# A change to a kernel

A Trainium2 kernel in raw Bass. Each change is traced through the code before it is run; then its result is given, and at the end why.

## The inputs

The reference program's inputs, by name, type and shape:

~~~text
L0_attn_inputs: float32 [8, 512, 128]
L0_attn_wq0: float32 [128, 128]
L0_attn_wq1: float32 [128, 128]
L0_attn_wk0: float32 [128, 128]
L0_attn_wk1: float32 [128, 128]
L0_attn_wv: float32 [128, 128]
L0_attn_wo: float32 [128, 128]
L0_attn_l0: float32 [8]
L0_attn_l1: float32 [8]
L0_attn_l2: float32 [8]
L0_attn_l3: float32 [8]
L0_attn_ln_w: float32 [16, 8]
L0_attn_ln_b: float32 [16, 8]
L0_ffn_gate_w: float32 [128, 4]
L0_ffn_gate_b: float32 [4]
L0_ffn_sw1: float32 [2, 128, 512]
L0_ffn_sb1: float32 [2, 512]
L0_ffn_sw2: float32 [2, 512, 128]
L0_ffn_sb2: float32 [2, 128]
L0_ffn_rw1: float32 [4, 128, 512]
L0_ffn_rb1: float32 [4, 512]
L0_ffn_rw2: float32 [4, 512, 128]
L0_ffn_rb2: float32 [4, 128]
L1_attn_Wq: float32 [128, 128]
L1_attn_bq: float32 [128]
L1_attn_Wk: float32 [128, 128]
L1_attn_bk: float32 [128]
L1_attn_Wv: float32 [128, 128]
L1_attn_bv: float32 [128]
L1_attn_Wo: float32 [128, 128]
L1_attn_bo: float32 [128]
L1_ffn_router_w: float32 [64, 128]
L1_ffn_correction_bias: float32 [64]
L1_ffn_up_w: float32 [64, 128, 64]
L1_ffn_down_w: float32 [64, 64, 128]
L1_ffn_shared_up_w: float32 [128, 256]
L1_ffn_shared_down_w: float32 [256, 128]
L2_attn_ln_w: float32 [128]
L2_attn_ln_b: float32 [128]
L2_attn_Wq: float32 [128, 128]
L2_attn_Wk: float32 [128, 128]
L2_attn_Wv: float32 [128, 256]
L2_attn_conv_q: float32 [128, 4]
L2_attn_conv_k: float32 [128, 4]
L2_attn_conv_v: float32 [256, 4]
L2_attn_Wb: float32 [128, 4]
L2_attn_Wa: float32 [128, 4]
L2_attn_A_log: float32 [4]
L2_attn_dt_bias: float32 [4]
L2_attn_Wg: float32 [128, 256]
L2_attn_norm_w: float32 [64]
L2_attn_Wo: float32 [256, 128]
L2_ffn_gate_w: float32 [128, 8]
L2_ffn_gate_b: float32 [8]
L2_ffn_w1: float32 [8, 128, 512]
L2_ffn_b1: float32 [8, 512]
L2_ffn_w2: float32 [8, 512, 128]
L2_ffn_b2: float32 [8, 128]
L3_attn_Wq: float32 [128, 1024]
L3_attn_Wk: float32 [128, 1024]
L3_attn_Wv: float32 [128, 1024]
L3_attn_Wo: float32 [1024, 128]
L3_attn_bo: float32 [128]
L3_attn_rel_pos_bias: float32 [16, 128]
L3_ffn_w_gate: int32 [384, 128]
L3_ffn_w_up: int32 [384, 128]
L3_ffn_w_down: int32 [128, 384]
~~~

## The kernel

This version passes the check below. Parts that the changes do not touch are left out, as marked.

~~~python
from contextlib import ExitStack, contextmanager
import numpy as np
import concourse.bass as bass
from concourse import mybir
P = 128
D = 128
B, T = 8, 512
NT = B * T // P
QT = T // P
EPS = 1e-5
ALU = mybir.AluOpType
ACT = mybir.ActivationFunctionType
AX = mybir.AxisListType
# ... lines 14 to 21 left out
    def ps(self, name, shape, dt=F32):
        return self.ctx.enter_context(self.nc.psum_tensor(f"{self.name}_{name}", shape, dt))
    def sem(self, name):
        s = self.ctx.enter_context(self.nc.semaphore(f"{self.name}_{name}"))
        self.sems.append(s)
        return s
# ... lines 28 to 46 left out
        self.eng, self.sem, self.per, self.k = eng, sem, per, 0
# ... lines 48 to 59 left out
def norm_phase(nc, R, name, combine, second=None, store=None):
    with phase(nc, name) as p:
# ... lines 62 to 71 left out
        pT = p.ps("pT", [P, 2, T])
# ... lines 73 to 78 left out
        s_pT = p.sem("pT")
        s_xT = p.sem("xT")
        with nc.Block() as block:
# ... lines 82 to 92 left out
            def _(act):
                def body(i, first, last):
# ... lines 95 to 101 left out
                    for u in range(2):
                        n = i * 2 + u
                        for v in range(NV):
                            act.wait_ge(s_pT, scaled(act, n, NV, v + 1))
                            if v == 0:
                                nc.scalar.activation(R.xnT[:, bass.ds(n * T, T)], pT[:, (v + u * NV) % 2], ACT.Copy).then_inc(s_xT, 1)
                            else:
                                nc.scalar.activation(R.xn2T[:, bass.ds(n * T, T)], pT[:, (v + u * NV) % 2], ACT.Identity,
                                                     bias=second[1], scale=second[0]).then_inc(s_xT, 1)
                run_bodies(act, B // 2, body)
            @block.tensor
            def _(pe):
                def body(i, first, last):
                    for u in range(2):
                        n = i * 2 + u
                        for v in range(NV):
# ... lines 118 to 120 left out
                            for j in range(QT):
                                ins = nc.tensor.transpose(pT[:, (v + u * NV) % 2, j * P:(j + 1) * P],
                                                          (xm if v else xn)[:, u, j], R.ident[:, :])
# ... lines 124 to 126 left out
            def _(dve):
                c = Chain(dve, s_dve, per)
                def body(i, first, last):
                    for u in range(2):
# ... lines 131 to 140 left out
                        for v in range(NV):
                            dve.drain()
                            for j in range(QT):
                                src = R.x[:, bass.ds(n * QT + j, 1), :].rearrange("p a d -> p (a d)") if v == 0 else xn[:, u, j]
                                nc.vector.bn_stats(stats[:, u, j], src)
# ... lines 146 to 150 left out
                            dst = xm if v else xn
                            if v == 0:
                                src = xb
                                if not first:
                                    dve.wait_ge(s_pT, scaled(dve, i, 2 * NV))
                            else:
                                src = xn[:, u]
                            c.link(nc.vector.tensor_tensor(dst[:, u], src, mv[:, u, :, 0:1].broadcast_to([P, QT, D]), ALU.subtract))
                            dve.wait_ge(s_rs, scaled(dve, n, NV, v + 1))
                            nc.vector.tensor_tensor(dst[:, u], dst[:, u], rs[:, u].rearrange("p (a o) -> p a o", o=1).broadcast_to([P, QT, D]),
                                                    ALU.mult).then_inc(s_xn, 1)
                            if v == 0 and (store is not None or second):
                                dve.wait_ge(s_xn, scaled(dve, n, NV, v + 1))
                            if v == 0 and store is not None:
                                dve.nop(nofuse=True)
                                nc.vector.tensor_copy(store[:, bass.ds(n * QT, QT), :], xn[:, u])
# ... lines 167 to 182 left out
NH, DH = 16, 8
STACK = 9 * DH
def project_phase(nc, R, name, wqk, bqk, wv, bv, parts, vtok, qscale=None, mean=None):
    M2 = len(wqk)
    with phase(nc, name) as p:
# ... lines 188 to 193 left out
        ps = p.ps("ps", [P, 2, T])
# ... lines 195 to 200 left out
        s_split = p.sem("split")
# ... lines 202 to 221 left out
        with nc.Block() as block:
            @block.sync
            def _(sp):
# ... lines 225 to 233 left out
                with sp.Fori(0, NBODY) as i:
                    at = At(sp, i)
                    for g in range(2 * M2):
                        u, m = divmod(g, M2)
                        sp.wait_ge(s_split, at(2 * M2, g + 1))
                        for k in range(3):
                            dst = parts[m % 2, bass.ds((i * 2 + u) * NH, NH), m // 2, 2 - k if m % 2 else k, :, :]
                            sp.dma_start(dst, part[:, g % 4, k]).then_inc(s_put[g % 4], 16)
# ... lines 242 to 244 left out
            def _(pe):
                pe.wait_ge(s_w, 16 * nw)
                def body(i, first, last):
                    at = At(pe, i)
                    for u in range(2):
# ... lines 250 to 261 left out
                        for j in range(QT):
                            ins = nc.tensor.transpose(pvt[:, u, j * P:(j + 1) * P], vT[:, u, j * P:(j + 1) * P], R.ident[:, :])
# ... lines 264 to 274 left out
            def _(act):
                act.wait_ge(s_w, 16 * nw)
                def body(i, first, last):
                    at = At(act, i)
                    for u in range(2):
                        for m in range(M2):
# ... lines 281 to 290 left out
                            for dst in (full[:, g % 2], part[:, g % 4, 0]):
                                ins = nc.scalar.activation(dst, ps[:, g % 2], ACT.Identity, bias=bias[:, m:m + 1],
                                                           scale=qsc[:, 0:1] if qscale is not None and m % 2 == 0 else 1.0)
# ... lines 294 to 299 left out
                        nc.scalar.activation(vtok[:, bass.ds((i * 2 + u) * NH, NH), :, :DH],
                                             pvt[:, u].rearrange("p (q h d) -> p h q d", q=QT, h=NH), ACT.Copy).then_inc(s_v, 1)
                        if mean is not None:
                            act.wait_ge(s_mean, at(2, u + 1))
                            nc.scalar.activation(mean["sum"][:, bass.ds((i * 2 + u) * QT, QT), :], pm[:, u, :QT * NH].rearrange("p (q h) -> p q h", h=NH), ACT.Copy).then_inc(s_mcp, 1)
                run_bodies(act, NBODY, body)
            @block.vector
            def _(dve):
                dve.wait_ge(s_w, 16 * nw)
                def body(i, first, last):
                    at = At(dve, i)
                    for u in range(2):
                        for m in range(M2):
# ... lines 313 to 319 left out
                            if mean is not None and m == 1:
                                nc.vector.reduce_sum(kbar[:, u], x, AX.X)
# ... lines 322 to 325 left out
                                nc.vector.tensor_scalar(kblk[:, u], hmask[:, :], kbar[:, u], None, ALU.mult).then_inc(s_kblk, 1)
                            nc.vector.tensor_copy(pt[:, 1], r1)
                            dve.drain()
                            nc.vector.tensor_tensor(pt[:, 2], r1, pt[:, 1], ALU.subtract).then_inc(s_split, 1)
                run_bodies(dve, NBODY, body)
RUNS = ((0, 0, 3), (0, 1, 2), (0, 2, 1), (1, 0, 2), (2, 0, 1))
def attend_phase(nc, R, name, maps, parts, ext, gain, vtok, heads, masks=None, lamb=None, negmax=None):
    N = B * NH
    UN = 4
    GH = UN // maps
    NG = N // GH
    NB = 4
    causal = masks is not None
    NX = 4 if causal else 0
# ... lines 340 to 345 stand in the diff
        ex = p.sb("ex", [NX + 3, 2, T])
        exb = p.sb("exb", [NX + 3, 2, T], BF16)
        mx = p.sb("mx", [P, NB, IT])
        m0 = p.sb("m0", [IT, 3, P])
        mp = p.sb("mp", [IT, 2, 3, P], BF16)
        E = p.sb("E", [P, 2, UN, T])
        vs = p.sb("vs", [P, 2, GH, QT, DV])
        gs = p.sb("gs", [P, 2, GH])
        gains = p.sb("gains", [P, N])
        oT = p.sb("oT", [P, 2, T])
        rz = p.sb("rz", [P, QT, UN])
        o1 = p.sb("o1", [P, GH, QT, DH])
        if causal:
# ... lines 359 to 368 stand in the diff
        s_p1 = p.sem("p1")
        s_mx = p.sem("mx")
        s_mt = p.sem("mt")
        s_mp = p.sem("mp")
        s_p2 = p.sem("p2")
        s_e = p.sem("e")
        s_pv = p.sem("pv")
        s_oT = p.sem("oT")
# ... lines 377 to 387 stand in the diff
                sp.dma_start(ex[:, :, :], ext).then_inc(s_c, 16)
                sp.dma_start(gains[:, :], gain).then_inc(s_c, 16)
                if causal:
                    sp.dma_start(mk[:, :, :], masks).then_inc(s_c, 16)
                sp.wait_ge(s_cb, 1)
                src = exb[:, 0:1].broadcast_to([NX + 3, NB * UN, T])
                sp.dma_start(qs[STACK:, :, :, :].rearrange("r b x t -> r (b x) t"), src).then_inc(s_ce, 16)
                src = exb[:, 1:2].broadcast_to([NX + 3, NB * UN, T])
                sp.dma_start(ks[STACK:, :, :, :].rearrange("r b x t -> r (b x) t"), src).then_inc(s_ce, 16)
# ... lines 397 to 403 stand in the diff
                        for dst, side, f in ((qs, 0, a), (ks, 1, b)):
                            src = parts[side, bass.ds((i * NB + h) * GH, GH), :, f:f + many, :, :].rearrange("n m k d t -> (k d) (n m) t")
                            sp.dma_start(dst[rows, u], src).then_inc(s_in[u], 16)
                        row += many * DH
                def maxima(at, h):
                    sp.wait_ge(s_mp, of(at, 1, h, 1))
                    for k in range(3):
                        dst = qs[K1 + k:K1 + k + 1, h % NB].rearrange("r x (j q) -> r (x j) q", q=P)
                        sp.dma_start(dst, mp[:, h % 2, k]).then_inc(s_mr[h % NB], 16)
                def body(i, first, last):
                    at = At(sp, i)
                    if first:
                        load(at, i, 0, True)
# ... lines 417 to 426 left out
            def _(pool):
                pool.wait_ge(s_c, 48 if causal else 32)
                nc.gpsimd.memset(vtok[:, :, :, DH:], 1.0)
                pool.drain()
                def body(i, first, last):
                    at = At(pool, i)
                    for g in range(NB):
                        if not (first and g < 2):
                            pool.wait_ge(s_pv, of(at, QT, g - 2, QT))
                        n = bass.ds((i * NB + g) * GH, GH)
                        nc.gpsimd.tensor_copy(gs[:, g % 2], gains[:, n])
                        nc.gpsimd.tensor_copy(vs[:, g % 2], vtok[:, n, :, :]).then_inc(s_vs, 1)
                run_bodies(pool, COUNT, body)
            @block.tensor
            def _(pe):
# ... lines 442 to 542 stand in the diff
                run_bodies(act, COUNT, body)
# ... lines 544 to 564 stand in the diff
                        ins = V.tensor_copy(mp[:, h % 2, k // 2], m0[:, k // 2])
                        if k == 5:
                            ins.then_inc(s_mp, 1)
# ... lines 568 to 574 stand in the diff
                    dve.drain()
                    if k == 0:
                        dve.wait_ge(s_tr, of(at, 1, g, 1))
                        V.reciprocal(rz[:, :, :].rearrange("p j x -> p x j"), res[:, :, :, DH])
                    elif k == 1 and maps == 1:
                        V.tensor_tensor(dst, res[:, :, :, :DH], inv.broadcast_to(shape), ALU.mult).then_inc(s_st, 1)
                    elif k == 1:
                        for x in range(GH):
                            V.scalar_tensor_tensor(out=o1[:, x], in0=res[:, 2 * x + 1, :, :DH], scalar=lamb[:, 0:1],
                                                   in1=inv[:, 2 * x + 1].broadcast_to(shape[:1] + shape[2:]), op0=ALU.mult, op1=ALU.mult)
                        V.tensor_tensor(dst, res[:, 0::2, :, :DH], inv[:, 0::2].broadcast_to(shape), ALU.mult)
                    elif maps == 2:
                        V.tensor_tensor(dst, dst, o1[:, :, :, :], ALU.add).then_inc(s_st, 1)
# ... lines 588 to 607 stand in the diff
                run_bodies(dve, COUNT, body)
def outproj_phase(nc, R, name, heads, wo, bo=None, ln=None, mask=None):
    with phase(nc, name) as p:
        hb = p.sb("hb", [P, 2, QT, NH * DH])
        hT = p.sb("hT", [P, 2, T])
        w = p.sb("w", [P, D])
        bt = p.sb("bt", [P, QT, D])
        lw = p.sb("lw", [P, 2, QT, NH * DH])
        eps = p.sb("eps", [P, 1])
        mu = p.sb("mu", [P, 2, QT * NH])
        var = p.sb("var", [P, 2, QT * NH])
        rs = p.sb("rs", [P, 2, QT * NH])
        sq = p.sb("sq", [P, 2, QT, NH * DH])
        pT = p.ps("pT", [P, 2, T])
# ... lines 622 to 631 left out
        wide = lambda a: a.rearrange("p (g o) -> p g o", o=1).broadcast_to([P, QT * NH, DH])
        with nc.Block() as block:
# ... lines 634 to 642 left out
            def _(dve):
# ... lines 644 to 646 left out
                def body(i, first, last):
                    at = At(dve, i)
                    for u in range(2):
# ... lines 650 to 654 left out
                        src = heads[:, bass.ds(n * NH * QT, NH * QT), :]
                        if ln is not None:
                            src = src.rearrange("p (h q) d -> p q h d", q=QT)
                            nc.vector.tensor_copy(h.rearrange("p q (h d) -> p q h d", d=DH), src)
                            dve.drain()
                            nc.vector.reduce_sum(mu[:, u], grp(h), AX.X)
# ... lines 661 to 667 left out
                            nc.vector.reduce_sum(var[:, u], grp(sq[:, u]), AX.X)
# ... lines 669 to 678 left out
                        else:
                            for q in range(QT):
                                m = mask[:, q, bass.ds(n * NH, NH)].rearrange("p (h o) -> p h o", o=1).broadcast_to([P, NH, DH])
                                s4 = src.rearrange("p (h q) d -> p h q d", q=QT)[:, :, q, :]
                                ins = nc.vector.tensor_tensor(h[:, q].rearrange("p (h d) -> p h d", d=DH), s4, m, ALU.mult)
                            ins.then_inc(s_h, 1)
                    for u in range(2):
                        n = i * 2 + u
                        dve.wait_ge(s_y, at(2, u + 1))
                        dst = R.s[:, bass.ds(n * QT, QT), :]
                        if bo is not None:
                            nc.vector.tensor_tensor(dst, pY[:, u], bt[:, :, :], ALU.add).then_inc(s_out, 1)
                        else:
                            dve.nop(nofuse=True)
                            nc.vector.tensor_copy(dst, pY[:, u]).then_inc(s_out, 1)
                run_bodies(dve, NBODY, body)
            @block.scalar
            def _(act):
                if ln is not None:
                    act.wait_ge(s_eps, 1)
                def body(i, first, last):
                    at = At(act, i)
                    for u in range(2):
# ... lines 702 to 707 left out
                        nc.scalar.activation(hT[:, u], pT[:, u], ACT.Copy).then_inc(s_hT, 1)
                run_bodies(act, NBODY, body)
            @block.tensor
            def _(pe):
                pe.wait_ge(s_w, 16 * NW)
                def body(i, first, last):
                    at = At(pe, i)
                    for u in range(2):
# ... lines 716 to 718 left out
                        for q in range(QT):
                            ins = nc.tensor.transpose(pT[:, u, q * P:(q + 1) * P], hb[:, u, q], R.ident[:, :])
# ... lines 721 to 728 left out
def lambda_phase(nc, t, lam):
    with phase(nc, "lam") as p:
# ... lines 731 to 734 left out
        s_in, s_dot, s_e = p.sem("in"), p.sem("dot"), p.sem("e")
        with nc.Block() as block:
# ... lines 737 to 741 left out
            def _(dve):
# ... lines 743 to 745 left out
                nc.vector.reduce_sum(dot[:, :], pr[:, :, :], AX.X).then_inc(s_dot, 1)
                dve.wait_ge(s_e, 1)
# ... lines 748 to 751 left out
            def _(act):
                act.wait_ge(s_dot, 1)
                nc.scalar.activation(e[:, :], dot[:, :], ACT.Exp).then_inc(s_e, 1)
def layer0_attention(nc, R, t):
    with ExitStack() as ctx:
# ... lines 757 to 760 left out
        parts = nc.dram_tensor("parts0", (2, B * NH, 2, 3, DH, T), BF16).ap()
# ... lines 762 to 766 left out
def logits_phase(nc, R, name, gw, gb, NE, lg, xT=None):
    xT = R.xnT if xT is None else xT
    with phase(nc, name) as p:
# ... lines 770 to 776 left out
        with nc.Block() as block:
# ... lines 778 to 782 left out
            def _(pe):
                pe.wait_ge(s_w, 32)
                def body(i, first, last):
# ... lines 786 to 790 left out
                    for u in range(2):
# ... lines 792 to 795 left out
                        for q in range(QT):
                            ins = nc.tensor.transpose(pt[:, u, q * NE:(q + 1) * NE], lT[:, u, q * P:(q + 1) * P], R.ident[:NE, :NE])
# ... lines 798 to 800 left out
            def _(act):
                act.wait_ge(s_w, 32)
                def body(i, first, last):
# ... lines 804 to 809 left out
                    for u in range(2):
                        act.wait_ge(s_t, at(2, u + 1))
                        nc.scalar.activation(lg[:, bass.ds((i * 2 + u) * QT, QT), :],
                                             pt[:, u, :QT * NE].rearrange("p (q e) -> p q e", e=NE), ACT.Copy).then_inc(s_lg, 1)
                run_bodies(act, NBODY, body)
def top2_phase(nc, R, name, lg, NE, lower, wts, normalise, capacity=None, constants=None):
    with phase(nc, name) as p:
        mx = p.sb("mx", [P, NT, 1])
# ... lines 818 to 833 left out
        with nc.Block() as block:
# ... lines 835 to 841 left out
            def _(act):
                act.wait_ge(s_sub, 1)
                nc.scalar.activation(pr[:, :, :], pr[:, :, :], ACT.Exp).then_inc(s_exp, 1)
# ... lines 845 to 853 left out
            def _(dve):
# ... lines 855 to 857 left out
                nc.vector.tensor_tensor(pr[:, :, :], lg[:, :, :], wide(mx[:, :, :]), ALU.subtract).then_inc(s_sub, 1)
# ... lines 859 to 890 left out
def turn_weights_phase(nc, R, name, wts, NE, wT, b2=None):
    with phase(nc, name) as p:
# ... lines 893 to 897 left out
        s_b, s_st, s_t, s_wt, s_f, s_out = p.sem("b"), p.sem("st"), p.sem("t"), p.sem("wt"), p.sem("f"), p.sem("out")
        NBODY = B // 2
        with nc.Block() as block:
# ... lines 901 to 905 left out
            def _(dve):
                if b2 is None:
                    nc.vector.memset(R.f[:, :, :], 0.0)
                def body(i, first, last):
                    at = At(dve, i)
                    for u in range(2):
# ... lines 912 to 915 left out
                        nc.vector.tensor_copy(st[:, u], wts[:, bass.ds(n * QT, QT), :]).then_inc(s_st, 1)
# ... lines 917 to 924 left out
            def _(act):
                def body(i, first, last):
                    at = At(act, i)
                    for u in range(2):
                        act.wait_ge(s_t, at(2, u + 1))
                        if b2 is not None:
                            if not first:
                                act.wait_ge(s_f, at(2, u - 1))
                            nc.scalar.activation(wt[:, u], pt[:NE, u], ACT.Copy).then_inc(s_wt, 1)
                        else:
                            nc.scalar.activation(wT[:NE, bass.ds((i * 2 + u) * T, T)], pt[:NE, u], ACT.Copy).then_inc(s_wt, 1)
                run_bodies(act, NBODY, body)
            @block.tensor
            def _(pe):
                if b2 is not None:
                    pe.wait_ge(s_b, 16)
                def body(i, first, last):
                    at = At(pe, i)
                    for u in range(2):
                        pe.wait_ge(s_st, at(2, u + 1))
# ... lines 945 to 958 left out
def experts_phase(nc, R, name, NE, w1, b1, w2, wts, U=4):
    with phase(nc, name) as p:
# ... lines 961 to 969 left out
        s_w = [p.sem("w0"), p.sem("w1")]
# ... lines 971 to 976 left out
        IT = 2 * B
        with nc.Block() as block:
            @block.sync
            def _(sp):
                sp.dma_start(bb[:, :, :], b1).then_inc(s_b, 16)
                def body(i, first, last):
                    at = At(sp, i)
                    for v in range(2):
# ... lines 985 to 987 left out
                        sp.dma_start(a1[:, v].rearrange("p u f -> p (u f)"), w1[bass.ds(e, 1), :, :].rearrange("o p f -> (o p) f")).then_inc(s_w[v], 16)
# ... lines 989 to 1071 left out
def pick_phase(nc, R, name, negmax, total, count, mask):
    with phase(nc, name) as p:
        N = B * NH
        GONE = -3.0e38
        sp_ = p.sb("sp", [P, QT, N])
# ... lines 1077 to 1079 left out
        pT = p.ps("pT", [P, T])
        pM = p.ps("pM", [P, T])
        s_sp, s_t, s_mk, s_m = p.sem("sp"), p.sem("t"), p.sem("mk"), p.sem("m")
        scale = DH ** -0.5
# ... lines 1084 to 1118 left out
def layer1_attention(nc, R, t):
    with ExitStack() as ctx:
# ... lines 1121 to 1126 left out
        parts = nc.dram_tensor("parts1", (2, B * NH, 1, 3, DH, T), BF16).ap()
# ... lines 1128 to 1132 left out
def route_phase(nc, R, name, lg, cbias, comb):
    NE, G, M = 64, 8, 8
    CH = 8
    with phase(nc, name) as p:
# ... lines 1137 to 1144 left out
        gs = p.sb("gs", [P, CH, G])
# ... lines 1146 to 1212 left out
def pairs_phase(nc, R, name, NPAIR, w1, w2, sel, cA, cB):
    NC = cB.shape[0]
    with phase(nc, name) as p:
# ... lines 1216 to 1223 left out
        s_w = [p.sem("w0"), p.sem("w1")]
# ... lines 1225 to 1232 left out
        IT = 2 * B
        with nc.Block() as block:
            @block.sync
            def _(sp):
                def body(i, first, last):
                    at = At(sp, i)
                    for v in range(2):
# ... lines 1240 to 1242 left out
                        for k, src in enumerate((w1, w2, sel)):
                            dst = a[:, v, k] if k < 2 else a[:, v, 2:].rearrange("p k f -> p (k f)")
                            sp.dma_start(dst, src[bass.ds(e, 1), :, :].rearrange("o p f -> (o p) f")).then_inc(s_w[v], 16)
# ... lines 1246 to 1375 left out
        IT = 2 * U
# ... lines 1377 to 1442 left out
def layer3_attention(nc, R, t):
    PAIRS, DW = 8, 64
    IR = 2 * QT
# ... lines 1446 to 1452 left out
    with phase(nc, "att3") as p:
# ... lines 1454 to 1460 left out
        S = p.sb("S", [P, RING, T])
        nm = p.sb("nm", [P, 2, IR])
        E = p.sb("E", [P, IR, T])
# ... lines 1464 to 1466 left out
        oT = p.sb("oT", [P, T])
        bo = p.sb("bo", [P, QT * D])
        pA = p.ps("pA", [P, T])
        pS = p.ps("pS", [P, 2, 2, T])
        pT = p.ps("pT", [P, 2, T])
        pO = p.ps("pO", [P, T])
        s_c = p.sem("c")
        s_z = p.sem("z")
        s_w = [p.sem("w0"), p.sem("w1")]
# ... lines 1476 to 1479 left out
        s_mx = p.sem("mx")
        s_e = p.sem("e")
# ... lines 1482 to 1491 left out
        def split(r):
            return r // IR % 2, r % 2, r % IR // 2
# ... lines 1494 to 1497 left out
        with nc.Block() as block:
            @block.sync
            def _(sp):
# ... lines 1501 to 1503 left out
                def body(i, first, last):
                    at = At(sp, i)
                    for m in range(PAIRS):
# ... lines 1507 to 1512 left out
                        if not begin:
                            sp.wait_ge(s_mx, at(ROWS, IR * (m - 1)))
# ... lines 1515 to 1518 left out
            def _(pool):
                def divide(at, t_):
                    u, _, j = split(2 * t_)
                    pool.wait_ge(s_r, at(STEPS, t_ + 1))
                    for h in range(2):
                        k = 2 * j + h
                        nc.gpsimd.tensor_tensor(E[:, k, :width(j)], E[:, k, :width(j)], rz[:, u, k:k + 1].broadcast_to([P, width(j)]), ALU.mult).then_inc(s_n, 1)
# ... lines 1526 to 1536 left out
            def _(pe):
# ... lines 1538 to 1551 left out
                def scores(at, t_, first):
# ... lines 1553 to 1555 left out
                    if not (first and t_ < 2):
                        pe.wait_ge(s_mx, at(ROWS, 2 * t_ - 2))
# ... lines 1558 to 1570 left out
                def weigh(at, t_, first):
                    u, _, j = split(2 * t_)
                    if j == 0:
                        m = t_ // QT
                        pe.wait_ge(s_pc, at(3 * PAIRS, 3 * m + 3))
                        if not (first and m == 0):
                            pe.wait_ge(s_oc, at(PAIRS, m))
                    if (2 * t_ % IR in BY_ACT) != ((2 * t_ + 1) % IR in BY_ACT):
                        wait_copy(pe, at, 2 * t_)
                    wait_copy(pe, at, 2 * t_ + 1)
                    for k in range(j + 1):
                        for h in range(2):
                            cols = HALVES[h]
                            ins = nc.tensor.matmul(pO[cols, j * P:(j + 1) * P], v[:, u, k, cols], WT[:, (2 * t_ + h) % RING, k * P:(k + 1) * P],
                                                   start=(k == 0), stop=(k == j), skip_group_check=True)
                    ins.then_inc(s_o, 1)
# ... lines 1587 to 1628 left out
            def _(act):
                def leave(at, k, m, first):
# ... lines 1631 to 1637 left out
                    dst = (qT[:, u], kT[:, u], v[:, u].rearrange("p q f -> p (q f)"))[k]
                    nc.scalar.activation(dst, pA[:, :], ACT.Copy).then_inc(s_pc, 1)
                def expo(at, r, first):
                    u, h, j = split(r)
                    act.wait_ge(s_mx, at(ROWS, r + 1))
                    if not (first and r < IR):
                        act.wait_ge(s_t, at(ROWS, r + 1 - IR))
                    k = r % IR
                    nc.scalar.activation(E[:, k, :width(j)], S[:, r % RING, :width(j)], ACT.Exp, bias=nm[:, u, k:k + 1], scale=-1.0,
                                         accum_out=Z[:, u, k:k + 1]).then_inc(s_e, 1)
# ... lines 1648 to 1687 left out
            def _(dve):
# ... lines 1689 to 1691 left out
                def extreme(at, r, first):
                    u, h, j = split(r)
                    w_ = width(j)
                    dve.wait_ge(s_sc, at(STEPS, r // 2 + 1))
                    if r % IR == 0:
                        dve.wait_ge(s_b[u], at(16 * PAIRS // 2, 16 * (r // IR // 2 + 1)))
                    if not (first and r < RING):
                        dve.wait_ge(s_e, at(ROWS, r + 1 - RING))
                    dve.nop(nofuse=True)
                    off = h * BW + (QT - 1 - j) * P
                    k = r % IR
                    nc.vector.tensor_tensor_reduce(out=S[:, r % RING, :w_], in0=pS[:, r // 2 % 2, h, :w_], in1=bias[:, u, off:off + w_], scale=-1.0 / DW,
                                                   scalar=3.0e38, op0=ALU.add, op1=ALU.min, accum_out=nm[:, u, k:k + 1]).then_inc(s_mx, 1)
# ... lines 1705 to 1715 left out
                def add(at, b, m):
                    dst = R.s[:, bass.ds(b * QT, QT), :].rearrange("p q d -> p (q d)")
# ... lines 1718 to 1747 left out
HALF = B // 2
def decay_phase(nc, R, name, lg, ab, a_log):
    with phase(nc, name) as p:
# ... lines 1751 to 1753 left out
        s_c, s_al, s_e, s_az, s_g = (p.sem(k) for k in ("c", "al", "e", "az", "g"))
# ... lines 1755 to 1788 left out
def conv_phase(nc, R, name, w, taps, q, k, v, aside):
    PAD = 3
    with phase(nc, name) as p:
# ... lines 1792 to 1797 left out
        ps = p.ps("ps", [P, 2, T])
        s_w, s_mm, s_raw, s_conv, s_silu, s_turn, s_v = (p.sem(n) for n in ("w", "mm", "raw", "conv", "silu", "turn", "v"))
        IT = 8
        with nc.Block() as block:
# ... lines 1802 to 1817 left out
            def _(act):
# ... lines 1819 to 1823 left out
                def silu(at, i, g, first):
                    u, m = divmod(g, 4)
                    act.wait_ge(s_conv, at(IT, g + 1))
                    if m < 2:
                        dst = (q, k)[m][:, bass.ds((i + u * HALF) * T, T)]
                    else:
                        dst = vy[:, m % 2]
# ... lines 1831 to 1877 left out
            def _(pool):
                def body(i, first, last):
                    at = At(pool, i)
                    for u in range(2):
                        for m in range(2):
                            aside(pool, (i * 2 + u) * 2 + m)
                            pool.wait_ge(s_turn, at(4, 2 * u + m + 1))
                            dst = v[u][:, bass.ds(i * (NC2 * HV // D), NC2 * HV // D), :].rearrange("p n (c d) -> p (n c) d", d=HV)
# ... lines 1886 to 1888 left out
def unit_phase(nc, R, name, q, k, hblk):
    with phase(nc, name) as p:
# ... lines 1891 to 1894 left out
        ps = p.ps("ps", [P, 2, T])
        s_c, s_eps, s_sq, s_ss, s_rt, s_un = (p.sem(n) for n in ("c", "eps", "sq", "ss", "rt", "un"))
        with nc.Block() as block:
# ... lines 1898 to 1901 left out
            def _(pool):
                nc.gpsimd.memset(eps[:, 0:1], HK * 1e-6)
                nc.gpsimd.memset(eps[:, 1:2], 1e-6).then_inc(s_eps, 1)
                def body(i, first, last):
                    at = At(pool, i)
                    for m in range(2):
                        if not first:
                            pool.wait_ge(s_ss, at(2, m - 1))
                        src = (q, k)[m][:, bass.ds(i * T, T)]
# ... lines 1911 to 1935 left out
            def _(dve):
                def body(i, first, last):
                    at = At(dve, i)
                    for m in range(2):
                        dst = (q, k)[m][:, bass.ds(i * T, T)]
# ... lines 1941 to 1946 left out
def chunks_phase(nc, R, name, ab, q, k, kd, inv, at_, last_g, tiles):
    LV = (2, 4, 8, 16)
    with phase(nc, name) as p:
# ... lines 1950 to 1957 left out
        G = p.sb("G", [P, T])
        ks = p.sb("ks", [P, 2, T])
        qs = p.sb("qs", [P, 2, T])
        kt = p.sb("kt", [P, T])
        L = p.sb("L", [P, 2, T])
        Lm = p.sb("Lm", [P, 2, 2, T])
        X = p.sb("X", [P, 2, T])
# ... lines 1965 to 2097 left out
        S = p.sb("S", [P, 2, 2, HALF, HV])
# ... lines 2099 to 2103 left out
        pS = p.ps("pS", [P, 2, T])
        pO = p.ps("pO", [P, 2, T])
        s_z = p.sem("z")
        s_st = p.sem("st")
        s_st2 = p.sem("st2")
        s_A, s_R, s_U, s_Uc, s_Sd, s_S, s_O, s_Oc = (p.sem(n) for n in ("A", "R", "U", "Uc", "Sd", "S", "O", "Oc"))
        IT = 4
# ... lines 2111 to 2240 left out
        py = p.ps("py", [P, 2, T])
# ... lines 2242 to 2335 left out
        mx = p.sb("mx", [P, NT, 1])
# ... lines 2337 to 2437 left out
        s_st = [p.sem("st0"), p.sem("st1")]
# ... lines 2439 to 2537 left out
        park = {n: nc.dram_tensor(f"park_{n}", (P, NT, D), F32).ap() for n in "xs"}
# ... lines 2539 to 2607 left out
        R.xn2T = ctx.enter_context(nc.sbuf_tensor("xn2T", [P, B * T], F32))
# ... lines 2609 to 2730 left out
        R = Resident()
        def keep(name, shape, dt=F32):
            return ctx.enter_context(nc.sbuf_tensor(name, shape, dt))
        R.x = keep("x", [P, NT, D])
        R.xnT = keep("xnT", [P, B * T])
        R.s = keep("s", [P, NT, D])
        R.f = keep("f", [P, NT, D])
        R.ident = keep("ident", [P, P])
# ... lines 2739 to 2798 left out
~~~

## The check

Each version is built for the chip and then run in the instruction-level simulator with its race detector on. The run must end, and the outputs must be finite and agree with the reference within bounds. A version can fail by a data race, a semaphore race, a deadlock, NaN or inf, wrong values, a read of memory that it has not written, or a refusal by the build. The simulator fills memory that was never written with NaN and refuses most reads of bytes that still belong to an earlier tile.

## Change 1, to the kernel above

~~~diff
--- before.py
+++ after.py
@@ -340,6 +340,13 @@
     K1, K2 = STACK + NX, STACK + NX + 3
     IT = UN * QT
     DV = DH + 1
+    if causal:
+        CELLS = [((0, 1, 2, 3), 0), ((0, 1), 1), ((2, 3), 1)] + [((x,), j) for j in (2, 3) for x in range(UN)]
+        PLAN = ((0,), (1, 3), (2,), (4, 7), (5,), (6, 8), (9,), (10,))
+    else:
+        CELLS = [((x,), j) for x in range(UN) for j in range(QT)]
+        PLAN = tuple((2 * s, 2 * s + 1) for s in range(8))
+    NP1, NP2 = len(CELLS), 2 * QT
     with phase(nc, name) as p:
         qs = p.sb("qs", [K2, NB, UN, T], BF16)
         ks = p.sb("ks", [K2, NB, UN, T], BF16)
@@ -359,10 +366,9 @@
             mk = p.sb("mk", [P, 3, P])
             mb = p.sb("mb", [P, 3, P], BF16)
         pS = p.ps("pS", [P, 2, T])
-        pX = p.ps("pX", [P, 2, T])
-        pO = p.ps("pO", [P, 2, T])
-        pM = p.ps("pM", [P, T])
-        pT = p.ps("pT", [P, T])
+        pX = p.ps("pX", [P, 2, 2, T])
+        pO = p.ps("pO", [P, T])
+        pMT = p.ps("pMT", [P, T])
         s_c, s_cb, s_ce, s_z = (p.sem(k) for k in ("c", "cb", "ce", "z"))
         s_in = [p.sem(f"in{u}") for u in range(NB)]
         s_mr = [p.sem(f"mr{u}") for u in range(NB)]
@@ -377,11 +383,17 @@
         s_tr = p.sem("tr")
         s_st = p.sem("st")
         s_vs = p.sem("vs")
+        s_m0 = p.sem("m0")
         COUNT = NG // NB
         NL = 2 * len(RUNS) * 16
         w1 = lambda j: (j + 1) * P if causal else T
         q0 = lambda kt: kt * P if causal else 0
         of = lambda at, per, h, k: at(NB * per, per * h + k)
+        def places(c):
+            w = T - q0(c // 2)
+            if 2 * w > T:
+                return pX[:, c % 2, :, :w], True
+            return pX[:, c % 2, 0, :2 * w].rearrange("p (n w) -> p n w", n=2), False
         with nc.Block() as block:
             @block.sync
             def _(sp):
@@ -397,7 +409,7 @@
                 sp.wait_ge(s_ce, 32)
                 def load(at, i, h, free):
                     if not free:
-                        sp.wait_ge(s_p2, of(at, IT, h - NB, IT))
+                        sp.wait_ge(s_p2, of(at, NP2, h - NB, NP2))
                     u, row = h % NB, 0
                     for a, b, many in RUNS:
                         rows = slice(row, row + many * DH)
@@ -442,101 +454,116 @@
                 pe.wait_ge(s_cb, 1)
                 pe.wait_ge(s_ce, 32)
                 pe.wait_ge(s_z, 1)
-                def pass1(at, h, r, early):
-                    u, (x, j) = h % NB, divmod(r, QT)
-                    if r == 0:
+                def pass1(at, h, c, early):
+                    u, (xs, j), bank = h % NB, CELLS[c], (h * NP1 + c) % 2
+                    if c == 0:
                         pe.wait_ge(s_in[u], at(NL, NL * (h // NB + 1)))
-                    if not (early and r < 2):
-                        pe.wait_ge(s_mx, of(at, IT, h, r - 1))
+                    if not (early and c < 2):
+                        pe.wait_ge(s_mx, of(at, NP1, h, c - 1))
                     w = w1(j)
-                    ins = nc.tensor.matmul(pS[:, r % 2, :w], qs[:K1, u, x, j * P:(j + 1) * P], ks[:K1, u, x, :w], start=True, stop=not causal)
+                    for n, x in enumerate(xs):
+                        ins = nc.tensor.matmul(pS[:, bank, n * w:(n + 1) * w], qs[:K1, u, x, j * P:(j + 1) * P], ks[:K1, u, x, :w],
+                                               start=(n == 0), stop=not causal, skip_group_check=True)
                     if causal:
-                        ins = nc.tensor.matmul(pS[:, r % 2, w - P:w], mb[:, 2], mb[:, 0], start=False, stop=True)
+                        many = len(xs)
+                        dst = pS[:, bank, :many * w].rearrange("p (n w) -> p n w", n=many)[:, :, w - P:]
+                        ins = nc.tensor.matmul(dst, mb[:, 2], mb[:, 0:1].broadcast_to([P, many, P]), start=False, stop=True, skip_group_check=True)
                     ins.then_inc(s_p1, 1)
                 def turn_maxima(at, h, early):
-                    pe.wait_ge(s_mx, of(at, IT, h, IT))
-                    if not early:
-                        pe.wait_ge(s_mp, of(at, 1, h, 0))
-                    nc.tensor.transpose(pM[:IT, :P], mx[:, h % NB], R.ident[:, :]).then_inc(s_mt, 1)
-                def pass2(at, g, s, early):
-                    kt, x = divmod(s, UN)
-                    if s == 0:
+                    pe.wait_ge(s_mx, of(at, NP1, h, NP1))
+                    if not (early and h == 0):
+                        pe.wait_ge(s_m0, of(at, 1, h, 0))
+                    if not (early and h < 3):
+                        pe.wait_ge(s_st, of(at, 1, h, -2))
+                    nc.tensor.transpose(pMT[:IT, :P], mx[:, h % NB], R.ident[:, :]).then_inc(s_mt, 1)
+                def pass2(at, g, c, early):
+                    kt, xp = divmod(c, 2)
+                    if c == 0:
                         pe.wait_ge(s_mr[g % NB], at(48, 48 * (g // NB + 1)))
-                    if not (early and s < 2):
-                        pe.wait_ge(s_e, of(at, IT, g, s - 1))
-                    w = T - q0(kt)
-                    ins = nc.tensor.matmul(pX[:, s % 2, :w], ks[:, g % NB, x, kt * P:(kt + 1) * P], qs[:, g % NB, x, q0(kt):], start=True, stop=not causal)
-                    if causal:
-                        ins = nc.tensor.matmul(pX[:, s % 2, :P], mb[:, 2], mb[:, 1], start=False, stop=True)
+                    if not (early and c < 2):
+                        pe.wait_ge(s_e, of(at, NP2, g, c - 1))
+                    dst, apart = places(c)
+                    for n in range(2):
+                        x = 2 * xp + n
+                        ins = nc.tensor.matmul(dst[:, n], ks[:, g % NB, x, kt * P:(kt + 1) * P], qs[:, g % NB, x, q0(kt):],
+                                               start=(apart or n == 0), stop=not causal, skip_group_check=True)
+                    if causal and apart:
+                        for n in range(2):
+                            ins = nc.tensor.matmul(dst[:, n, :P], mb[:, 2], mb[:, 1], start=False, stop=True, skip_group_check=True)
+                    elif causal:
+                        ins = nc.tensor.matmul(dst[:, :, :P], mb[:, 2], mb[:, 1:2].broadcast_to([P, 2, P]), start=False, stop=True, skip_group_check=True)
                     ins.then_inc(s_p2, 1)
                 def weigh(at, g, kt, early):
                     if kt == 0:
                         pe.wait_ge(s_vs, of(at, 1, g, 1))
                         if not early:
-                            pe.wait_ge(s_oT, of(at, 1, g, -1))
-                    pe.wait_ge(s_e, of(at, IT, g, UN * (kt + 1)))
+                            pe.wait_ge(s_oT, of(at, 1, g, 0))
+                    pe.wait_ge(s_e, of(at, NP2, g, 2 * (kt + 1)))
                     w = T - q0(kt)
                     for x in range(UN):
-                        ins = nc.tensor.matmul(pO[32 * x:32 * x + DV, g % 2, q0(kt):], vs[:, g % 2, x // maps, kt], E[:, kt % 2, x, :w],
+                        ins = nc.tensor.matmul(pO[32 * x:32 * x + DV, q0(kt):], vs[:, g % 2, x // maps, kt], E[:, kt % 2, x, :w],
                                                start=(kt == 0), stop=(kt == QT - 1), tile_position=(0, 32 * x), skip_group_check=True)
                     ins.then_inc(s_pv, 1)
-                def turn_results(at, g, early):
+                def turn_results(at, g, early, ahead):
                     pe.wait_ge(s_oT, of(at, 1, g, 1))
+                    pe.wait_ge(s_m0, of(at, 1, g, 1 + ahead))
                     if not early:
                         pe.wait_ge(s_st, of(at, 1, g, 0))
                     for j in range(QT):
-                        ins = nc.tensor.transpose(pT[:, j * P:(j + 1) * P], oT[:, g % 2, j * P:(j + 1) * P], R.ident[:, :])
+                        ins = nc.tensor.transpose(pMT[:, j * P:(j + 1) * P], oT[:, g % 2, j * P:(j + 1) * P], R.ident[:, :])
                     ins.then_inc(s_tr, 1)
                 def body(i, first, last):
                     at = At(pe, i)
                     if first:
-                        for r in range(IT):
-                            pass1(at, 0, r, True)
+                        for c in range(NP1):
+                            pass1(at, 0, c, True)
                         turn_maxima(at, 0, True)
-                        for r in range(IT):
-                            pass1(at, 1, r, False)
+                        for c in range(NP1):
+                            pass1(at, 1, c, False)
                         pass2(at, 0, 0, True)
                     for g in range(NB):
-                        for s in range(IT):
-                            if not (last and g + 2 >= NB):
-                                pass1(at, g + 2, s, False)
-                            if s == 1 and not (last and g + 1 >= NB):
-                                turn_maxima(at, g + 1, False)
-                            h = g + (s + 1) // IT
+                        for s in range(NP2):
+                            for c in PLAN[s]:
+                                if not (last and g + 2 >= NB):
+                                    pass1(at, g + 2, c, False)
+                            h = g + (s + 1) // NP2
                             if not (last and h >= NB):
-                                pass2(at, h, (s + 1) % IT, first and h == 0)
-                            if s % UN == 0 and s:
-                                weigh(at, g, s // UN - 1, first and g < 2)
+                                pass2(at, h, (s + 1) % NP2, first and h == 0)
+                            if s == 0 and not (last and g + 1 >= NB):
+                                turn_maxima(at, g + 1, first)
                             if s == 0 and not (first and g == 0):
                                 weigh(at, g - 1, QT - 1, False)
-                            if s == 5 and not (first and g == 0):
-                                turn_results(at, g - 1, first and g == 1)
+                            if s % 2 == 0 and s:
+                                weigh(at, g, s // 2 - 1, first and g == 0)
+                            if s == 4 and not (first and g == 0):
+                                turn_results(at, g - 1, first and g == 1, 1 if last and g + 1 >= NB else 2)
                     if last:
                         weigh(at, NB - 1, QT - 1, False)
-                        turn_results(at, NB - 1, False)
+                        turn_results(at, NB - 1, False, 0)
                 run_bodies(pe, COUNT, body)
             @block.scalar
             def _(act):
-                def expo(at, g, s, first):
-                    kt, x = divmod(s, UN)
-                    if s == 0:
+                def expo(at, g, c, first):
+                    kt, xp = divmod(c, 2)
+                    if c == 0:
                         act.wait_ge(s_vs, of(at, 1, g, 1))
-                    act.wait_ge(s_p2, of(at, IT, g, s + 1))
-                    if x == 0 and not (first and g == 0 and kt < 2):
+                    act.wait_ge(s_p2, of(at, NP2, g, c + 1))
+                    if xp == 0 and not (first and g == 0 and kt < 2):
                         act.wait_ge(s_pv, of(at, QT, g, kt - 1))
                     w = T - q0(kt)
-                    nc.scalar.activation(E[:, kt % 2, x, :w], pX[:, s % 2, :w], ACT.Exp, scale=gs[:, g % 2, x // maps:x // maps + 1]).then_inc(s_e, 1)
+                    gain_of = 2 * xp // maps
+                    nc.scalar.activation(E[:, kt % 2, 2 * xp:2 * xp + 2, :w], places(c)[0], ACT.Exp, scale=gs[:, g % 2, gain_of:gain_of + 1]).then_inc(s_e, 1)
                 def results(at, g, early):
                     act.wait_ge(s_pv, of(at, QT, g, QT))
                     if not early:
                         act.wait_ge(s_tr, of(at, 1, g, -1))
-                    nc.scalar.activation(oT[:, g % 2], pO[:, g % 2], ACT.Copy).then_inc(s_oT, 1)
+                    nc.scalar.activation(oT[:, g % 2], pO[:, :], ACT.Copy).then_inc(s_oT, 1)
                 def body(i, first, last):
                     at = At(act, i)
                     for g in range(NB):
-                        for s in range(IT):
+                        for s in range(NP2):
                             expo(at, g, s, first)
-                            if s == 2 and not (first and g == 0):
+                            if s == 1 and not (first and g == 0):
                                 results(at, g - 1, first and g < 3)
                     if last:
                         results(at, NB - 1, False)
@@ -544,21 +571,24 @@
             @block.vector
             def _(dve):
                 V = nc.vector
-                V.memset(pO[:, :, :], 0.0).then_inc(s_z, 1)
+                V.memset(pO[:, :], 0.0).then_inc(s_z, 1)
                 dve.wait_ge(s_c, 48 if causal else 32)
                 if causal:
                     V.tensor_copy(mb[:, :, :], mk[:, :, :])
                 V.tensor_copy(exb[:, :, :], ex[:, :, :]).then_inc(s_cb, 1)
-                def extreme(at, h, r):
-                    dve.wait_ge(s_p1, of(at, IT, h, r + 1))
-                    V.reduce_max(mx[:, h % NB, r:r + 1], pS[:, r % 2, :w1(r % QT)], AX.X).then_inc(s_mx, 1)
+                def extreme(at, h, c):
+                    (xs, j), bank = CELLS[c], (h * NP1 + c) % 2
+                    dve.wait_ge(s_p1, of(at, NP1, h, c + 1))
+                    src = pS[:, bank, :len(xs) * w1(j)].rearrange("p (n w) -> p n w", n=len(xs))
+                    dst = mx[:, h % NB].rearrange("p (x j) -> p x j", j=QT)[:, xs[0]:xs[0] + len(xs), j]
+                    V.reduce_max(dst, src, AX.X).then_inc(s_mx, 1)
                 def split(at, i, h, early, k):
                     dve.drain()
                     if k == 0:
                         if negmax is not None:
                             V.tensor_scalar(negmax[:, bass.ds((i * NB + h) * IT, IT)], mx[:, h % NB], -DH ** -0.5, None, ALU.mult)
                         dve.wait_ge(s_mt, of(at, 1, h, 1))
-                        V.tensor_scalar(m0[:, 0], pM[:IT, :P], -1.0, None, ALU.mult)
+                        V.tensor_scalar(m0[:, 0], pMT[:IT, :P], -1.0, None, ALU.mult).then_inc(s_m0, 1)
                     elif k % 2:
                         if k == 1 and not early:
                             dve.wait_ge(s_mr[(h - 2) % NB], at(48, 48 * ((h - 2) // NB + 1)))
@@ -568,7 +598,7 @@
                     else:
                         V.tensor_tensor(m0[:, k // 2], m0[:, k // 2 - 1], mp[:, h % 2, k // 2 - 1], ALU.subtract)
                 def store(at, i, g, k):
-                    res = pT[:, :].rearrange("p (j x d) -> p x j d", j=QT, x=UN)
+                    res = pMT[:, :].rearrange("p (j x d) -> p x j d", j=QT, x=UN)
                     inv = rz[:, :, :].rearrange("p j (x o) -> p x j o", o=1)
                     dst = heads[:, bass.ds((i * NB + g) * GH * QT, GH * QT), :].rearrange("p (x j) d -> p x j d", j=QT)
                     shape = [P, GH, QT, DH]
@@ -588,20 +618,22 @@
                 def body(i, first, last):
                     at = At(dve, i)
                     if first:
-                        for r in range(IT):
-                            extreme(at, 0, r)
+                        for c in range(NP1):
+                            extreme(at, 0, c)
                         for k in range(6):
                             split(at, i, 0, True, k)
-                        for r in range(IT):
-                            extreme(at, 1, r)
+                        for c in range(NP1):
+                            extreme(at, 1, c)
                     for g in range(NB):
-                        for s in range(IT):
-                            if not (last and g + 2 >= NB):
-                                extreme(at, g + 2, s)
-                            if 2 <= s < 8 and not (last and g + 1 >= NB):
-                                split(at, i, g + 1, first and g + 1 < 2, s - 2)
-                            if 9 <= s < 12 and not (first and g == 0):
-                                store(at, i, g - 1, s - 9)
+                        for s in range(NP2):
+                            for c in PLAN[s]:
+                                if not (last and g + 2 >= NB):
+                                    extreme(at, g + 2, c)
+                            for k in ((), (0,), (1, 2), (3, 4), (5,), (), (), ())[s]:
+                                if not (last and g + 1 >= NB):
+                                    split(at, i, g + 1, first and g + 1 < 2, k)
+                            if 5 <= s < 8 and not (first and g == 0):
+                                store(at, i, g - 1, s - 5)
                     if last:
                         for k in range(3):
                             store(at, i, NB - 1, k)
~~~

### Trace

1. The diff in order.
 - Adds `CELLS`, `PLAN`, `NP1`, `NP2`. With masks there are 11 cells, otherwise 16; `NP2` is 8.
 - PSUM: `pX` grows to four banks, `pO` shrinks to one, and `pM` and `pT` become one `pMT`.
 - Adds `s_m0` and `places`. The `load` wait counts `NP2`.
 - PE: `pass1` takes a cell (bank `(h * NP1 + c) % 2`), `turn_maxima` and `turn_results` share `pMT`, `pass2` makes two maps per step, and `weigh` uses the single `pO`. `body` walks `PLAN`.
 - ACT: `expo` covers two maps with one gain, and `results` reads the single `pO`.
 - DVE: `extreme` takes a cell, `split` increments `s_m0`, `store` reads `pMT`, and `body` walks `PLAN`.

2. PSUM space. `pS` takes 2 banks, `pX` 4, `pO` 1 and `pMT` 1, so 8 in all. The Trainium skill's page on PSUM gives eight 2 KiB banks per partition, so the layout fits exactly.

3. Shapes in `pass1` with masks. Cell 0 has four maps at w=128, 512 columns. Cells 1 and 2 have two maps at w=256, 512 columns. Cells 3 to 6 have w=384 and cells 7 to 10 have w=512. Each stays inside one bank. `start=(n == 0)` clears the bank's written bits once, and the later maps take disjoint columns whose bits are clear, so they overwrite. The mask matmul then adds onto the last 128 columns of each map. Closed.

4. `pass2` and `places`. With masks, kt=0 (w=512) and kt=1 (w=384) go apart, one bank per map, each with its own `start`. At kt=2 the two maps fill 512 columns and at kt=3 they fill 256, in half 0, with `start` only on n=0. The mask adds to the first 128 columns of each. Bank reuse: step c waits for `s_e` at 8g+c-1, which covers step c-2. `pass2` and `expo` both run c in order 0..7, so the count names the right step. Closed.

5. Shared `pMT`. At body g, s=0, `turn_maxima(g+1)` waits `s_m0` >= g+1 and, when not (early and g+1 < 3), `s_st` >= g-1. The second means `store(g-2)` has finished reading. At s=4, `turn_results(g-1, ..., 2)` waits `s_m0` >= g-1+3 = g+2, which covers the read by `split(g+1, 0)`. For last g=3, `ahead` is 1 and the value is 4, already reached by group 3's split. The tail call has 3+1+0 = 4. The `s_st` increment comes after the last read of `res`: at k=1 for `maps == 1`, and at k=2 otherwise. Closed.

6. Single `pO`. `weigh(g, 0)` at s=2 waits `s_oT` >= g. `results(g-1)` comes after `expo(g, 1)` and needs `weigh(g-1, 3)`, issued by PE at s=0. PE reaches that after `pass2(g, 1)`, which needs only the exponentials of group g-1. No cycle. The zeroing of the unwritten `pO` rows by `V.memset` is still awaited through `s_z`.

7. `gain_of = 2 * xp // maps`. With `maps == 2` both maps of a pair share index xp. With `maps == 1` the second map takes the gain of index 2xp instead of 2xp+1. Is that wrong? Only if neighbouring gains differ, and the contents of `gain` are left out. Open, with no verdict from it.

8. `pass1` against `extreme`, order without masks. `PLAN` is (0,1),(2,3),...,(14,15), ascending. Cell c waits `s_mx` at 16h+c-1 and `extreme` waits `s_p1` at 16h+c+1. Each index equals its place in the sequence. Closed for that branch.

9. The same with masks. The prologue runs 0..10 in order for h=0 and h=1, so both semaphores stand at 22 when finished. From h=2 the order is `PLAN`: 0, 1, 3, 2, 4, 7, 5, 6, 8, 9, 10. The counts still use c, not the place. Is the difference harmless? By hand for h=2, base 22:
 - `pass1(0)` needs mx 21, then p1 becomes 23. `extreme(0)` needs p1 23, then mx becomes 23.
 - `pass1(1)` needs mx 22, p1 24. `extreme(1)` needs 24, mx 24.
 - `pass1(3)` needs mx 24, p1 25. `extreme(3)` needs p1 26, so DVE stands until `pass1(2)`.
 - `pass1(2)` needs mx 23, already met, p1 26. `extreme(3)` runs, mx 25. `extreme(2)` needs 25, mx 26.
 - `pass1(4)` needs mx 25, p1 27. `extreme(4)` needs p1 27, mx 27.
 - `pass1(7)` needs `s_mx` >= 22+6 = 28. Only five cells of this group have been produced, so mx cannot pass 27 without `extreme(7)`. That one waits `s_p1` >= 22+8 = 30, while p1 stands at 27.

10. Can another increment free the pair? `s_mx` is incremented by `extreme`, and `s_p1` by `pass1`; no other printed line touches either. Both queues are in order here: PE waits inside `pass1(at, 2, 7, False)` at s=3, and DVE arrives at `extreme(at, 2, 7)` at s=3. PE needs mx 28 and DVE needs p1 30, so neither moves. ACT then stops for lack of `s_p2`. This holds whatever the timing. `last` does not spare it at g=0, because `g + 2 >= NB` is 2 >= 4, false.

11. DVE's work in between, in case it stops sooner. `split(1, 0)` at s=1 waits `s_mt` for group 1, which PE issues at s=0 after its `s_mx` >= 22. It sits behind `extreme(3)`, which PE releases at s=2. PE's steps there need `s_e` >= 1 and 2, and ACT gets `s_p2` for those steps. So the run does reach s=3.

12. A second fault on the way. `pass1(4)` for h=2 uses bank (22+4)%2 = 0, last written by cell 2, bank (22+2)%2 = 0. Its wait, mx 25, is met by `extreme(3)`, while `extreme(2)` brings 26. So `pass1(4)` may write bank 0 while `extreme(2)` still reads it. The Trainium skill's page on PSUM says that a TensorE write and a VectorE read of one bank and quadrant at once raise a collision. Between the two, PE waits for `s_e` in `pass2(0, 3)` and `weigh(0, 0)`, which says nothing about DVE. Whether they overlap depends on the timing of ACT and DVE.

13. Whether the masked branch is taken rests on the calls of `attend_phase`, which are left out. The code keeps a separate path for `masks`, so at least one call is likely to use it.

14. Weighing. The stall at `pass1(7)` against `extreme(7)` is certain on every schedule once a masked call reaches its first main group. The bank overlap at cell 4 comes slightly earlier but is only possible, and the gain question is unsettled. The forecast is a hang: PE waits for a maximum that DVE cannot take, because `PLAN` leaves index order while the semaphore counts do not.

Verdict before the run: it deadlocks (chance of passing: 4 in 100).

### Result

The version failed with a data race.

~~~text
PsumBankConflict: PSUM bank conflict (core 0): DVE READ(att0_pS) and the earlier PE WRITE(att0_pS) both use PSUM bank 0, partitions 0-31, and nothing orders them: the earlier instruction is PE instruction #195 and engine DVE is only synchronized with PE instructions through #185.
Prior Instruction I-1769 :  PE Matmult out=[dt.float32@att0_pS_set+256:[[1024, 128], [1, 128]]] in=[dt.bfloat16@att0_mb_set:[[384, 128], [1, 128]], dt.bfloat16@att0_mb_set+256:[[384, 128], [1, 128]]] start_tensor_calc=False stop_tensor_calc=True tile_size=(128, 128) tile_position=(0, 0)  update:S[att0_p1]++1
Current Instruction I-3606 : DVE TensorReduce wait:S[att0_p1]>=25 out=[dt.float32@att0_mx_set+41:[[64, 128], [4, 2]]] in=[dt.float32@att0_pS_set:[[1024, 128], [256, 2], [1, 256]]] op=AluOpType.max axis=AxisListType.X  update:S[att0_mx]++1
~~~

## Trying a fix

Step 12 found this. DVE's read, `S[att0_p1]>=25` into `att0_mx_set+41`, is `extreme` of cell 2, group 2; PE #195, writing `att0_pS_set+256`, is cell 4's mask matmul in bank 0. The masked `PLAN` must follow index order, as the counts do; that also removes step 9's stall.

~~~diff
--- before.py
+++ after.py
@@ -343,5 +343,5 @@
     if causal:
         CELLS = [((0, 1, 2, 3), 0), ((0, 1), 1), ((2, 3), 1)] + [((x,), j) for j in (2, 3) for x in range(UN)]
-        PLAN = ((0,), (1, 3), (2,), (4, 7), (5,), (6, 8), (9,), (10,))
+        PLAN = ((0,), (1, 2), (3,), (4, 5), (6,), (7, 8), (9,), (10,))
     else:
         CELLS = [((x,), j) for x in range(UN) for j in range(QT)]
~~~

With ascending cells, a `s_mx` count of 11h+c-1 proves that cell c-2, the last user of the bank, has been read, and `s_p1` at 11h+c+1 names cell c itself. Each step keeps its number of cells, all 11 appear once, and no space is added. The shared `pMT` and single `pO` waits recount well. The remaining risk is `gain_of` with `maps == 1`, which gives wrong values if neighbouring gains differ. Chance of passing: 80 in 100.

The patched version passed the check.

The pass confirms that index order removes both the bank overlap and the stall, since the second had to be passed too. The patched version was not run on a chip. The patch cures the fault and adds no wait. It gives up the interleaving of `PLAN`: cell 4 now goes with 5 instead of 7, and 7 with 8. The unmasked plan already ascends and needs no mending. The pass met no wrong values from `gain_of`, but the contents of `gain` stay unprinted.

## Why change 1 failed

The deciding rule is the message's: two engines on one bank and quadrant must be ordered. The Trainium skill's PSUM page says the same of the chip: a collision is an error, and colliding reads mostly get wrong data. The version with change 1 also lets cell 4 overwrite unread scores. Before the change `pass1(at, g + 2, s, False)` and `extreme(at, g + 2, s)` took the index from the place, so each count named the right reader.

The trace in hindsight. Step 12 found the exact pair. Step 14 then misranked it: "comes slightly earlier but is only possible". It took the report to depend on the timing of ACT and DVE. The wait that admits cell 4 needs 25 and the reader gives 26, and no other printed wait orders the two, so nothing orders them on any schedule. Both stand before cell 7 in their queues.

The stall of steps 9 and 10 recounts correctly. It comes later and was not reached, since the checker stopped first. The patched version has neither fault.

Step 7's question about `gain_of` did not decide anything: the patched version keeps that line and passes.

To carry over. When a plan reorders work whose banks and semaphore thresholds are computed from an index, recount each threshold by position and find whose increment meets it. In a run under the race detector, rank an unordered bank reuse that both queues reach before a later certain stall as the first failure, whatever the timing.
